# Half-partition DMA pieces issued one at a time, wider square folding in PSUM, and a new TensorE and VectorE issue order

A Trainium2 kernel in raw Bass, reviewed for correctness before it was run.

## The reference

~~~python
import numpy as np
import jax
import jax.numpy as jnp
def _softmax(x, axis=-1):
    return jax.nn.softmax(x, axis=axis)
def _gelu(x):
    return jax.nn.gelu(x, approximate=True)
def _silu(x):
    return jax.nn.silu(x)
def _sigmoid(x):
    return jax.nn.sigmoid(x)
def _layernorm(x, axis=-1, eps=1e-05):
    m = jnp.mean(x, axis=axis, keepdims=True)
    v = jnp.var(x, axis=axis, keepdims=True)
    return (x - m) / jnp.sqrt(v + eps)
def _scatter_add(tgt, idx, src, axis=0):
    return tgt.at[idx].add(src)
def _segment_sum(src, seg, n):
    return jax.ops.segment_sum(src, seg, n)
kernel_name = 'mk_xattn_ffn_d1_seqx_r2_c2380f'
def setup_inputs(seed: int=0):
    np.random.seed(seed)
    _w = jnp.asarray
    def _rec_inputs():
        import jax
        import jax.numpy as jnp
        _rk = jax.random.key(seed)
        x = -0.0003929 + 0.9999 * jax.random.normal(jax.random.fold_in(_rk, 1), (8, 512, 2048), jnp.float32)
        _lenS = 512 - jax.random.randint(jax.random.fold_in(_rk, 7), (8,), 0, max(1, 512 // 4) + 1, jnp.int32)
        _lenS2 = 512 - jax.random.randint(jax.random.fold_in(_rk, 8), (8,), 0, max(1, 512 // 4) + 1, jnp.int32)
        _ctx_4096P = jax.random.normal(jax.random.fold_in(_rk, 11), (8, 16, 2048), jnp.float32)
        _ctx_4096c = jax.random.dirichlet(jax.random.fold_in(_rk, 511), 0.3 * jnp.ones((16,), jnp.float32), (8, 512))
        _ctx_4096t = jnp.einsum('bsk,bkd->bsd', _ctx_4096c, _ctx_4096P)
        _ctx_4096t = _ctx_4096t * jax.lax.rsqrt(jnp.mean(jnp.square(_ctx_4096t)) + 1e-12) * 0.953939
        ctx_4096 = 2.81802e-05 + 1.00001 * (_ctx_4096t + 0.3 * jax.random.normal(jax.random.fold_in(_rk, 611), (8, 512, 2048), jnp.float32))
        return (x, ctx_4096)
    x, ctx_4096 = _rec_inputs()
    def _L0_xattn_setup():
        import jax, jax.numpy as jnp
        import numpy as np
        EMB_DIM = 256
        HEADS = 8
        key = jax.random.key(seed)
        kq, kk, kv = jax.random.split(key, 3)
        B, C, N = (8, EMB_DIM, 2048)
        q = jax.random.normal(kq, (B, C, N), dtype=jnp.float32)
        k = jax.random.normal(kk, (B, C, N), dtype=jnp.float32)
        v = jax.random.normal(kv, (B, C, N), dtype=jnp.float32)
        return {'q': q, 'k': k, 'v': v}
    _L0_xattn_all = _L0_xattn_setup()
    _L0_xattn_in = {k: v for k, v in _L0_xattn_all.items() if k in ()}
    del _L0_xattn_all
    def _L0_ffn_setup():
        import jax, jax.numpy as jnp
        import numpy as np
        LORA_SCALE = 16.0 / jnp.sqrt(16.0)
        TOP_K = 2
        key = jax.random.key(seed)
        k1, k2, k3, k4 = jax.random.split(key, 4)
        B_, S, D, O, E, R = (4, 1024, 2048, 2048, 4, 16)
        x = jax.random.normal(k1, (B_, S, D), dtype=jnp.float32)
        router_w = jax.random.normal(k2, (E, D), dtype=jnp.float32) * 0.02
        A = jax.random.normal(k3, (E, R, D), dtype=jnp.float32) * 0.02
        B = jax.random.normal(k4, (O,), dtype=jnp.float32)
        B = jax.random.normal(k4, (E, O, R), dtype=jnp.float32) * 0.02
        return {'x': x, 'router_w': router_w, 'A': A, 'B': B}
    _L0_ffn_all = _L0_ffn_setup()
    _L0_ffn_in = {k: v for k, v in _L0_ffn_all.items() if k in ('router_w', 'A', 'B')}
    del _L0_ffn_all
    return {'x': x, 'ctx_4096': ctx_4096, 'L0_ffn_router_w': _L0_ffn_in['router_w'], 'L0_ffn_A': _L0_ffn_in['A'], 'L0_ffn_B': _L0_ffn_in['B']}
def reference(x, ctx_4096, L0_ffn_router_w, L0_ffn_A, L0_ffn_B):
    import jax
    import jax.numpy as jnp
    def _L0_xattn_ref(q, k, v):
        import jax, jax.numpy as jnp
        import numpy as np
        EMB_DIM = 256
        HEADS = 8
        B, C, N = q.shape
        H = HEADS
        dh = C // H
        qh = q.transpose(0, 2, 1).reshape(B, N, H, dh)
        kh = k.transpose(0, 2, 1).reshape(B, N, H, dh)
        vh = v.transpose(0, 2, 1).reshape(B, N, H, dh)
        qh = jax.nn.softmax(qh, axis=3)
        kh = jax.nn.softmax(kh, axis=1)
        kvs = jnp.einsum('bnhd,bnhe->bhde', kh, vh)
        out = jnp.einsum('bnhd,bhde->bnhe', qh, kvs)
        return out.transpose(0, 2, 3, 1).reshape(B, C, N)
    def _L0_ffn_ref(x, router_w, A, B):
        import jax, jax.numpy as jnp
        import numpy as np
        LORA_SCALE = 16.0 / jnp.sqrt(16.0)
        TOP_K = 2
        D = x.shape[-1]
        flat = x.reshape(-1, D)
        logits = flat @ router_w.T
        topk_vals, topk_idx = jax.lax.top_k(logits, TOP_K)
        sparse = jnp.full_like(logits, -jnp.inf)
        rows = jnp.arange(logits.shape[0])[:, None]
        sparse = sparse.at[rows, topk_idx].set(topk_vals)
        gates = jax.nn.softmax(sparse, axis=-1)
        mid = jnp.einsum('tf,erf->ter', flat, A)
        all_deltas = jnp.einsum('ter,eor->teo', mid, B) * LORA_SCALE
        delta = jnp.einsum('te,teo->to', gates, all_deltas)
        return delta.reshape(*x.shape[:-1], -1)
    x = x + _L0_xattn_ref(_layernorm(x, axis=-1), ctx_4096, ctx_4096)
    x = x + _L0_ffn_ref(_layernorm(x, axis=-1), L0_ffn_router_w, L0_ffn_A, L0_ffn_B)
    return x
_drawn_inputs = setup_inputs
def setup_inputs(seed=0):
    import zlib
    import numpy as np
    out = dict(_drawn_inputs(seed))
    spreads = {}
    factors = {}
    for name, (base, spread) in spreads.items():
        noise = np.random.default_rng([zlib.crc32(name.encode()), seed]).standard_normal(out[name].shape)
        drawn = base * np.exp(spread * noise) if base else spread * noise
        out[name] = jnp.asarray(drawn.astype(out[name].dtype))
    for name, factor in factors.items():
        out[name] = (out[name] * factor).astype(out[name].dtype)
    return out
~~~

## The kernel before

This version passed the check below.

~~~python
from contextlib import ExitStack
import concourse.bass as bass
from concourse import mybir
P = 128
ALU = mybir.AluOpType
ACT = mybir.ActivationFunctionType
AX = mybir.AxisListType
F32 = mybir.dt.float32
F32R = mybir.dt.float32r
BF16 = mybir.dt.bfloat16
EPS = 1e-5
LORA_SCALE = 4.0
G = 4
CH = 4
NCH = G * CH
DH = 64
E = 4
R = 16
ER = E * R
NQ = ER + E + 1
COL_SUM = ER + E
COL_SQ = 72
COL_BEATS = 74
COL_RANK = COL_BEATS + 2 * E * E
COL_GREC = COL_RANK + E
COL_GSCALE = COL_GREC + 2
COL_MID = COL_GSCALE + 2
VW = P + 2
C_IDENT = 0
C_ONES = P
C_ORDER = 2 * P
C_HALF = 2 * P + 2 * E * E
C_WIDTH = C_HALF + 2
def after(eng, sem, value):
    if value > 0:
        eng.wait_ge(sem, value)
def xattn_lora_moe_kernel(nc, x, xt, ctxt, wt, bt, consts, out):
    N = x.shape[-1]
    NT = x.shape[0] * x.shape[1] // P
    NP = NT // 2
    W = N // G
    H2 = N // 2
    assert W == CH * P and N == NCH * P and P == 2 * DH and NT % 2 == 0
    x_rows = x.rearrange("b c n -> (b c) n")
    FIRST = -8
    LAST = 4 * (NT - 1) + 29
    with ExitStack() as stack:
        def sb(name, shape, dt=F32):
            return stack.enter_context(nc.sbuf_tensor(name, shape, dt))
        def bank(name, shape=(P, 512)):
            return stack.enter_context(nc.psum_tensor(name, list(shape), F32))
        def sem(name):
            return stack.enter_context(nc.semaphore(name))
        ctx_sb = sb("ctx_sb", [P, 4, NCH // 2, VW, 2])
        ek_sb = sb("ek_sb", [P, 2, NCH, P])
        x_sb = sb("x_sb", [P, 4, N])
        y_sb = sb("y_sb", [P, 8, NCH, P])
        attnT = sb("attnT", [P, 4, W])
        sq_a = sb("sq_a", [P, 2, H2])
        sq_b = sb("sq_b", [P, H2])
        sq_sum = sb("sq_sum", [P, 2, P])
        junk = sb("junk", [P, N], BF16)
        max_n = sb("max_n", [P, 2, P])
        kmax = sb("kmax", [P, 2])
        kmax_row = sb("kmax_row", [P, 2, P])
        kv_sb = sb("kv_sb", [P, 2, DH + 2])
        rden = sb("rden", [P, 2, CH])
        rz = sb("rz", [P, 2])
        bn_parts = sb("bn_parts", [P, 4, G, 6])
        bn_out = sb("bn_out", [P, 4, 2])
        x_sum = sb("x_sum", [P, 4])
        negmean1 = sb("negmean1", [P, 4])
        x_sq = sb("x_sq", [P, 4])
        var1e = sb("var1e", [P, 4])
        rstd1 = sb("rstd1", [P, 4])
        nbias1 = sb("nbias1", [P, 4])
        negmean2 = sb("negmean2", [P, 2])
        ex2 = sb("ex2", [P, 2])
        mean_sq = sb("mean_sq", [P, 2])
        var2e = sb("var2e", [P, 2])
        rstd2 = sb("rstd2", [P, 2])
        logits = sb("logits", [P, 2, E])
        lmax = sb("lmax", [P, 2])
        below_max = sb("below_max", [P, 2, E])
        beats_m = sb("beats_m", [P, 2, E, 2 * E])
        gexp = sb("gexp", [P, 2, E])
        gsel = sb("gsel", [P, 2, E])
        gsum = sb("gsum", [P, 2])
        gates = sb("gates", [P, 2, E])
        mid = sb("mid", [P, 2, 2 * ER])
        midT = sb("midT", [P, 2, 2 * P], F32R)
        cst = sb("cst", [P, C_WIDTH])
        w_sb = sb("w_sb", [P, NCH, NQ])
        w_mean = sb("w_mean", [P, ER + E])
        b_hi = sb("b_hi", [P, N], F32R)
        b_lo = sb("b_lo", [P, N], F32R)
        ident = cst[:, C_IDENT:C_IDENT + P]
        ones = cst[:, C_ONES:C_ONES + P]
        order_mask = cst[:, C_ORDER:C_ORDER + 2 * E * E]
        minus_half = cst[:, C_HALF:C_HALF + 1]
        b_rows = sq_a[:].rearrange("p h n -> p (h n)")
        kv_ps = [bank("kv_ps0"), bank("kv_ps1")]
        raw_ps = [bank("raw_ps0", (P, 2, 256)), bank("raw_ps1", (P, 2, 256))]
        num_ps = bank("num_ps", (P, 2, 512))
        delta_ps = [bank("delta_ps0"), bank("delta_ps1")]
        max_ps = num_ps[:, 0, 3 * P:4 * P]
        ctx_landed = [sem(f"ctx_landed{i}") for i in range(4)]
        x_landed = [sem(f"x_landed{i}") for i in range(4)]
        y_landed = [sem(f"y_landed{i}") for i in range(8)]
        out_stored = [sem(f"out_stored{i}") for i in range(8)]
        last_stored = sem("last_stored")
        cst_landed = sem("cst_landed")
        w_landed = sem("w_landed")
        b_landed = sem("b_landed")
        maxT_done = sem("maxT_done")
        kmaxT_done = sem("kmaxT_done")
        kv_done = sem("kv_done")
        num_done = sem("num_done")
        raw_done = sem("raw_done")
        sq_done = sem("sq_done")
        sq_folded = sem("sq_folded")
        sq_summed = sem("sq_summed")
        midT_done = sem("midT_done")
        delta_done = sem("delta_done")
        w_summed = sem("w_summed")
        tables_loaded = sem("tables_loaded")
        row_made = sem("row_made")
        x_summed = sem("x_summed")
        x_squared = sem("x_squared")
        ek_made = sem("ek_made")
        q_made = sem("q_made")
        sq_made = sem("sq_made")
        kv_copied = sem("kv_copied")
        gexp_made = sem("gexp_made")
        hi_made = sem("hi_made")
        w_mean_made = sem("w_mean_made")
        b_hi_made = sem("b_hi_made")
        max_made = sem("max_made")
        kmax_made = sem("kmax_made")
        bn_parts_made = sem("bn_parts_made")
        bn_made = sem("bn_made")
        negmean1_made = sem("negmean1_made")
        var1e_made = sem("var1e_made")
        nbias1_made = sem("nbias1_made")
        rz_made = sem("rz_made")
        rden_made = sem("rden_made")
        attn_made = sem("attn_made")
        out_made = sem("out_made")
        b_lo_made = sem("b_lo_made")
        negmean2_made = sem("negmean2_made")
        ex2_made = sem("ex2_made")
        w_centred = sem("w_centred")
        logits_made = sem("logits_made")
        lmax_made = sem("lmax_made")
        below_made = sem("below_made")
        beats_made = sem("beats_made")
        beats_masked = sem("beats_masked")
        rank_made = sem("rank_made")
        gsel_made = sem("gsel_made")
        gsum_made = sem("gsum_made")
        grec_made = sem("grec_made")
        gscale_made = sem("gscale_made")
        gates_made = sem("gates_made")
        mid_made = sem("mid_made")
        lo_made = sem("lo_made")
        kv_ones_made = sem("kv_ones_made")
        shifted = sem("shifted")
        x1_made = sem("x1_made")
        rstd1_made = sem("rstd1_made")
        mean_sq_made = sem("mean_sq_made")
        var2e_made = sem("var2e_made")
        rstd2_made = sem("rstd2_made")
        def tile_at(q, offset):
            t, g = divmod(q - offset, 4)
            return (t, g) if 0 <= t < NT else (None, g)
        def pair_at(q, offset):
            p, r = divmod(q - 4 - offset, 8)
            return p if r == 0 and 0 <= p < NP else None
        def delta_at(q):
            p, i = divmod(q - 21, 8)
            return (p, i) if 0 <= p < NP else (None, i)
        def chunks(g):
            return slice(g * CH, (g + 1) * CH)
        def cols(g):
            return slice(g * W, (g + 1) * W)
        def pair_slots(p):
            return slice(2 * (p % 4), 2 * (p % 4) + 2)
        block = stack.enter_context(nc.Block())
        @block.sync
        def _(sp):
            PIECES = 2
            CP = NCH // 2 // PIECES
            XW = N // PIECES
            YC = NCH // PIECES
            def load_ctx(t, k):
                c = slice(k * CP, (k + 1) * CP)
                sp.dma_start(ctx_sb[:, t % 4, c, :, :].rearrange("p a c b -> p a (c b)"),
                             ctxt[t][:, c, :, :].rearrange("p a c b -> p a (c b)")).then_inc(ctx_landed[t % 4], 16)
            def load_x(t, k):
                c = slice(k * XW, (k + 1) * XW)
                sp.dma_start(x_sb[:, t % 4, c], x_rows[t * P:(t + 1) * P, c]).then_inc(x_landed[t % 4], 16)
            def load_y(t, k):
                c = slice(k * YC, (k + 1) * YC)
                sp.dma_start(y_sb[:, t % 8, c, :], xt[t][:, c, :]).then_inc(y_landed[t % 8], 16)
            def store(t, k):
                c = slice(k * YC, (k + 1) * YC)
                sp.dma_start(out[t, :, c, :].rearrange("p j c -> p (j c)"),
                             y_sb[:, t % 8, c, :].rearrange("p j c -> p (j c)")).then_inc(out_stored[t % 8], 16)
            def store_last(i):
                c = slice(2 * i, 2 * i + 2)
                sp.dma_start(out[NT - 2:NT, :, c, :].rearrange("t p j c -> p t (j c)"),
                             y_sb[:, pair_slots(NP - 1), c, :].rearrange("p t j c -> p t (j c)")
                             ).then_inc(last_stored, 16)
            def whole(load, t):
                for k in range(PIECES):
                    load(t, k)
            def quarters_done(q, offset):
                return min(q - offset + 1, 4 * NT)
            sp.dma_start(cst[:], consts).then_inc(cst_landed, 16)
            whole(load_ctx, 0)
            whole(load_x, 0)
            whole(load_ctx, 1)
            sp.dma_start(w_sb[:], wt).then_inc(w_landed, 16)
            whole(load_x, 1)
            whole(load_ctx, 2)
            whole(load_y, 0)
            sp.dma_start(b_rows, bt).then_inc(b_landed, 16)
            whole(load_y, 1)
            whole(load_x, 2)
            whole(load_ctx, 3)
            STEP = 4 // PIECES
            for q in range(0, 4 * NT + 28, STEP):
                last = q + STEP - 1
                p, r = divmod(q - 26, 8)
                if 0 <= p < NP - 1:
                    t, k = 2 * p + r // STEP % 2, r // (2 * STEP)
                    after(sp, raw_done, quarters_done(q - 1, 7))
                    sp.wait_ge(out_made, 8 * p + 8 // PIECES * (k + 1))
                    store(t, k)
                t, r = divmod(q + 10, 4)
                if 3 <= t < NT:
                    after(sp, num_done, 4 * (t - 4) + r + STEP)
                    load_x(t, r // STEP)
                t, r = divmod(q, 4)
                if 2 <= t < NT:
                    after(sp, raw_done, quarters_done(q, 7))
                    if t >= 8:
                        sp.wait_ge(out_stored[t % 8], 16 * PIECES * (t // 8))
                    load_y(t, r // STEP)
                t, r = divmod(q + 16, 4)
                if t < NT:
                    sp.wait_ge(kv_done, 4 * (t - 4) + r + STEP)
                    load_ctx(t, r // STEP)
            for i in range(8):
                sp.wait_ge(out_made, 8 * (NP - 1) + i + 1)
                store_last(i)
            for k in range(8):
                uses = len(range(k, NT - 2, 8))
                sp.wait_ge(out_stored[k], 16 * PIECES * uses)
            sp.wait_ge(last_stored, 16 * 8)
        @block.gpsimd
        def _(pool):
            def shift(t, g):
                if t is None:
                    return
                if g == 0:
                    pool.wait_ge(row_made, t + 1)
                after(pool, kv_done, 4 * (t - 2) + g + 1)
                pool.tensor_tensor(ek_sb[:, t % 2, chunks(g), :].rearrange("p (a b) c -> p a b c", b=2),
                                   ctx_sb[:, t % 4, 2 * g:2 * g + 2, 1:P + 1, :].rearrange("p a c b -> p a b c"),
                                   kmax_row[:, t % 2, :].unsqueeze(1).unsqueeze(1).to_broadcast([P, 2, 2, P]),
                                   ALU.subtract).then_inc(shifted, 1)
            def add_x(t, g):
                if t is None:
                    return
                if g == 0:
                    pool.wait_ge(y_landed[t % 8], 32 * (t // 8 + 1))
                pool.wait_ge(attn_made, 4 * t + g + 1)
                y = y_sb[:, t % 8, chunks(g), :].rearrange("p j c -> p (j c)")
                pool.tensor_tensor(y, attnT[:, g, :], y, ALU.add).then_inc(x1_made, 1)
            def root1(q):
                t, g = tile_at(q, 0)
                if t is None or g:
                    return
                i = t % 4
                pool.wait_ge(var1e_made, t + 1)
                pool.tensor_tensor(rstd1[:, i:i + 1], var1e[:, i:i + 1], minus_half, ALU.pow).then_inc(rstd1_made, 1)
            def root2(q):
                p = pair_at(q, 13)
                if p is None:
                    return
                pool.wait_ge(negmean2_made, p + 1)
                pool.tensor_tensor(mean_sq[:], negmean2[:], negmean2[:], ALU.mult).then_inc(mean_sq_made, 1)
                pool.wait_ge(ex2_made, p + 1)
                pool.wait_ge(mean_sq_made, p + 1)
                pool.tensor_tensor(var2e[:], ex2[:], mean_sq[:], ALU.subtract).then_inc(var2e_made, 1)
                pool.wait_ge(var2e_made, p + 1)
                pool.tensor_tensor(rstd2[:], var2e[:], minus_half.to_broadcast([P, 2]),
                                   ALU.pow).then_inc(rstd2_made, 1)
            pool.memset(kv_sb[:], 1.0).then_inc(kv_ones_made, 1)
            pool.wait_ge(cst_landed, 16)
            for q in range(FIRST, LAST + 1):
                root1(q)
                shift(*tile_at(q, -3))
                root2(q)
                add_x(*tile_at(q, 5))
        @block.tensor
        def _(pe):
            def turn_max(q):
                t, g = tile_at(q, -4)
                if t is None or g:
                    return
                pe.wait_ge(max_made, 4 * t + 4)
                after(pe, attn_made, 4 * (t - 3) + 3)
                pe.transpose(max_ps, max_n[:, t % 2, :], ident).then_inc(maxT_done, 1)
            def spread_kmax(q):
                t, g = tile_at(q, -3)
                if t is None or g:
                    return
                pe.wait_ge(kmax_made, t + 1)
                after(pe, kv_copied, t - 1)
                pe.transpose(kv_ps[t % 2][:, P:2 * P], kmax[:, t % 2:t % 2 + 1].to_broadcast([P, P]),
                             ident).then_inc(kmaxT_done, 1)
            def kv(t, g):
                if t is None:
                    return
                if g == 0:
                    after(pe, kv_copied, t - 1)
                    after(pe, sq_summed, min(t - 2, NT))
                if g % 2 == 0:
                    pe.wait_ge(ek_made, 2 * t + g // 2 + 1)
                for j in range(g * CH, (g + 1) * CH):
                    for h in range(2):
                        d = slice(h * DH, (h + 1) * DH)
                        v = slice(h * (DH + 1), (h + 1) * (DH + 1))
                        mm = pe.matmul(kv_ps[t % 2][d, h:h + DH + 1], ek_sb[:, t % 2, j, d],
                                       ctx_sb[:, t % 4, j // 2, v, j % 2],
                                       start=(j == 0), stop=(j == NCH - 1), skip_group_check=True)
                mm.then_inc(kv_done, 1)
            def numerator(t, g):
                if t is None:
                    return
                if g == 0:
                    pe.wait_ge(kv_copied, t + 1)
                    pe.wait_ge(kmax_made, min(t + 3, NT))
                if g % 2 == 0:
                    pe.wait_ge(q_made, 2 * t + g // 2 + 1)
                after(pe, attn_made, 4 * t + g)
                for j in range(CH):
                    c = g * CH + j
                    for h in range(2):
                        d = slice(h * DH, (h + 1) * DH)
                        for half in range(2):
                            n = slice(half * DH, (half + 1) * DH)
                            mm = pe.matmul(num_ps[n, h, j * (DH + 1):(j + 1) * (DH + 1)],
                                           x_sb[d, t % 4, c * P + half * DH:c * P + (half + 1) * DH],
                                           kv_sb[d, t % 2, 0:DH + 1], start=True, stop=True, skip_group_check=True)
                mm.then_inc(num_done, 1)
            def project(t, g):
                if t is None:
                    return
                p, odd = divmod(t, 2)
                if g == 0:
                    after(pe, lo_made, p - 1)
                    if t == 0:
                        pe.wait_ge(w_centred, 1)
                pe.wait_ge(x1_made, 4 * t + g + 1)
                for j in range(g * CH, (g + 1) * CH):
                    for half in range(2):
                        c = slice(half * DH, (half + 1) * DH)
                        mm = pe.matmul(raw_ps[p % 2][c, odd, 0:NQ], y_sb[:, t % 8, j, c], w_sb[:, j, :],
                                       start=(odd == 0 and j == 0), stop=(j == NCH - 1), skip_group_check=True)
                mm.then_inc(raw_done, 1)
            def fold_squares(q):
                t, g = tile_at(q, 10)
                if t is None or g:
                    return
                pe.wait_ge(sq_made, 2 * t + 2)
                after(pe, kv_copied, min(t + 2, NT))
                after(pe, row_made, min(t + 4, NT))
                for k in range(NCH // 4):
                    for s in range(4):
                        sq = sq_b if k >= 2 else sq_a[:, t % 2, :]
                        at = (4 * k + s) % 8 * P
                        mm = pe.matmul(kv_ps[(t + 1) % 2][32 * s:32 * s + 32, 2 * P:3 * P], ones[:, 0:32],
                                       sq[:, at:at + P], start=(k == 0), stop=(k == 3), skip_group_check=True)
                mm.then_inc(sq_folded, 1)
            def sum_squares(q):
                t, g = tile_at(q, 12)
                if t is None or g:
                    return
                p, odd = divmod(t, 2)
                pe.wait_ge(sq_summed, t + 1)
                pe.matmul(raw_ps[p % 2][:, odd, COL_SQ:COL_SQ + 2], sq_sum[:, t % 2, :], ones[:, 0:2],
                          start=False, stop=True, skip_group_check=True).then_inc(sq_done, 1)
            def turn_mid(q):
                p = pair_at(q, 15)
                if p is None:
                    return
                pe.wait_ge(mid_made, 2 * p + 2)
                for d in range(2):
                    pe.transpose(raw_ps[p % 2][:, d, COL_MID:COL_MID + P], mid[:, d, :], ident).then_inc(midT_done, 1)
            def delta(p, i):
                if p is None:
                    return
                if i == 0:
                    pe.wait_ge(lo_made, p + 1)
                    if p == 0:
                        pe.wait_ge(b_hi_made, 1)
                        pe.wait_ge(b_lo_made, 4)
                after(pe, out_made, 8 * p + i - 1)
                for k in range(2):
                    j = 2 * i + k
                    to = delta_ps[i % 2][:, k * 2 * P:(k + 1) * 2 * P]
                    pe.matmul(to, b_hi[:, j * P:(j + 1) * P], midT[:, p % 2, :], start=True, stop=False)
                    mm = pe.matmul(to, b_lo[:, j * P:(j + 1) * P], midT[:, p % 2, :], start=False, stop=True)
                mm.then_inc(delta_done, 1)
            def sum_w():
                pe.wait_ge(w_landed, 16)
                for j in range(NCH):
                    mm = pe.matmul(raw_ps[1][:, 0, 0:NQ], ones, w_sb[:, j, :], start=(j == 0), stop=(j == NCH - 1))
                mm.then_inc(w_summed, 1)
            pe.wait_ge(cst_landed, 16)
            for _ in range(40):
                pe.transpose(raw_ps[0][:, 0, 0:P], ident, ident)
            for q in range(FIRST, LAST + 1):
                delta(*delta_at(q))
                turn_max(q)
                sum_squares(q)
                if q == 1:
                    sum_w()
                numerator(*tile_at(q, 5))
                spread_kmax(q)
                kv(*tile_at(q, 0))
                project(*tile_at(q, 7))
                fold_squares(q)
                turn_mid(q)
        @block.scalar
        def _(act):
            def spread_row(t):
                if not 0 <= t < NT:
                    return
                act.wait_ge(kmaxT_done, t + 1)
                after(act, shifted, 4 * (t - 1))
                act.activation(kmax_row[:, t % 2, :], kv_ps[t % 2][:, P:2 * P], ACT.Copy).then_inc(row_made, 1)
            def sum_x(t):
                if not 0 <= t < NT or t % 2 == 0:
                    return
                act.wait_ge(x_landed[t % 4], 32 * (t // 4 + 1))
                after(act, x_squared, t // 2)
                act.activation(junk[:], x_sb[:, t % 4, :], ACT.Copy,
                               accum_out=x_sum[:, t % 4:t % 4 + 1]).then_inc(x_summed, 1)
            def square_x(t):
                if not 0 <= t < NT or t % 2 == 0:
                    return
                act.wait_ge(negmean1_made, t // 2 + 1)
                act.activation(junk[:], x_sb[:, t % 4, :], ACT.Square, bias=negmean1[:, t % 4:t % 4 + 1],
                               accum_out=x_sq[:, t % 4:t % 4 + 1]).then_inc(x_squared, 1)
            def keys(t, h):
                if not 0 <= t < NT:
                    return
                act.wait_ge(shifted, 4 * t + 2 * h + 2)
                k = ek_sb[:, t % 2, 8 * h:8 * h + 8, :].rearrange("p j c -> p (j c)")
                act.activation(k, k, ACT.Exp).then_inc(ek_made, 1)
            def queries(t, h):
                if not 0 <= t < NT:
                    return
                act.wait_ge(nbias1_made, t + 1)
                half = x_sb[:, t % 4, h * H2:(h + 1) * H2]
                act.activation(half, half, ACT.Exp, bias=nbias1[:, t % 4:t % 4 + 1],
                               scale=rstd1[:, t % 4:t % 4 + 1]).then_inc(q_made, 1)
            def square_x1(t, h):
                if not 0 <= t < NT:
                    return
                act.wait_ge(x1_made, 4 * t + 2 * h + 2)
                after(act, sq_folded, t if h else t - 1)
                if t == 0 and h == 0:
                    act.wait_ge(b_lo_made, 4)
                to = sq_b[:] if h else sq_a[:, t % 2, :]
                act.activation(to, y_sb[:, t % 8, 8 * h:8 * h + 8, :].rearrange("p j c -> p (j c)"),
                               ACT.Square).then_inc(sq_made, 1)
            def copy_kv(t):
                if not 0 <= t < NT:
                    return
                act.wait_ge(rz_made, 2 * t + 2)
                after(act, num_done, 4 * (t - 1))
                if t == 0:
                    act.wait_ge(kv_ones_made, 1)
                act.activation(kv_sb[:, t % 2, 0:DH], kv_ps[t % 2][:, 1:DH + 1], ACT.Copy,
                               scale=rz[:, t % 2:t % 2 + 1]).then_inc(kv_copied, 1)
            def copy_squares(t):
                if not 0 <= t < NT:
                    return
                act.wait_ge(sq_folded, t + 1)
                after(act, sq_done, t - 1)
                act.activation(sq_sum[:, t % 2, :], kv_ps[(t + 1) % 2][:, 2 * P:3 * P], ACT.Copy,
                               scale=1.0 / 32.0).then_inc(sq_summed, 1)
            def gate_exp(q):
                p = pair_at(q, 14)
                if p is None:
                    return
                act.wait_ge(rstd2_made, p + 1)
                act.wait_ge(below_made, p + 1)
                for d in range(2):
                    act.activation(gexp[:, d, :], below_max[:, d, :], ACT.Exp,
                                   scale=rstd2[:, d:d + 1]).then_inc(gexp_made, 1)
            def mid_high(q):
                p = pair_at(q, 16)
                if p is None:
                    return
                act.wait_ge(midT_done, 2 * p + 2)
                after(act, delta_done, 8 * (p - 1))
                act.activation(midT[:, p % 2, :].rearrange("p (d c) -> p d c", d=2),
                               raw_ps[p % 2][:, :, COL_MID:COL_MID + P], ACT.Copy).then_inc(hi_made, 1)
            act.wait_ge(cst_landed, 16)
            act.activation(junk[:, 0:P], ident, ACT.Exp).then_inc(tables_loaded, 1)
            act.wait_ge(tables_loaded, 1)
            for q in range(FIRST, LAST + 1):
                T, r = divmod(q, 4)
                if r == 0:
                    mid_high(q)
                    square_x1(T - 2, 0)
                    copy_kv(T - 1)
                    sum_x(T + 1)
                if r == 1:
                    keys(T, 1)
                    spread_row(T + 1)
                    square_x1(T - 2, 1)
                    queries(T - 1, 1)
                if r == 2:
                    gate_exp(q)
                    square_x(T + 1)
                if r == 3:
                    copy_squares(T - 2)
                    keys(T + 1, 0)
                    queries(T, 0)
                if q == 2:
                    act.wait_ge(w_summed, 1)
                    act.activation(w_mean[:], raw_ps[1][:, 0, 0:ER + E], ACT.Copy,
                                   scale=1.0 / N).then_inc(w_mean_made, 1)
                if q == 0:
                    act.wait_ge(b_landed, 16)
                    act.activation(b_hi[:], b_rows, ACT.Copy).then_inc(b_hi_made, 1)
        @block.vector
        def _(dve):
            def max_part(t, g):
                if t is None:
                    return
                if g == 0:
                    dve.wait_ge(ctx_landed[t % 4], 32 * (t // 4 + 1))
                    after(dve, maxT_done, t - 1)
                c = slice(g * 32, (g + 1) * 32)
                dve.tensor_reduce(max_n[:, t % 2, c], ctx_sb[:, t % 4, :, 1 + g * 32:33 + g * 32, :].rearrange("p a c b -> p c a b"), AX.XY,
                                  ALU.max).then_inc(max_made, 1)
            def max_whole(q):
                t, g = tile_at(q, -4)
                if t is None or g:
                    return
                dve.wait_ge(maxT_done, t + 1)
                after(dve, num_done, 4 * (t - 3) + 4)
                after(dve, kmaxT_done, t - 1)
                dve.tensor_reduce(kmax[:, t % 2:t % 2 + 1], max_ps, AX.X, ALU.max).then_inc(kmax_made, 1)
            def bn_part(t, g):
                if t is None or t % 2:
                    return
                if g == 0:
                    dve.wait_ge(x_landed[t % 4], 32 * (t // 4 + 1))
                dve.bn_stats(bn_parts[:, t % 4, g, :], x_sb[:, t % 4, cols(g)]).then_inc(bn_parts_made, 1)
            def ln1_mean(q):
                t, g = tile_at(q, -3)
                if t is None or g or t % 2 == 0:
                    return
                dve.wait_ge(x_summed, t // 2 + 1)
                dve.tensor_scalar(negmean1[:, t % 4:t % 4 + 1], x_sum[:, t % 4:t % 4 + 1], -1.0 / N, None,
                                  ALU.mult).then_inc(negmean1_made, 1)
            def ln1_var(q):
                t, g = tile_at(q, -1)
                if t is None or g:
                    return
                i = t % 4
                if t % 2:
                    dve.wait_ge(x_squared, t // 2 + 1)
                    dve.tensor_scalar(var1e[:, i:i + 1], x_sq[:, i:i + 1], 1.0 / N, EPS, ALU.mult,
                                      ALU.add).then_inc(var1e_made, 1)
                else:
                    dve.wait_ge(bn_parts_made, 2 * t + 4)
                    dve.bn_aggr(bn_out[:, i, :], bn_parts[:, i, :, :].rearrange("p g s -> p (g s)")).then_inc(bn_made, 1)
                    dve.wait_ge(bn_made, t // 2 + 1)
                    dve.tensor_scalar(var1e[:, i:i + 1], bn_out[:, i, 1:2], EPS, None, ALU.add).then_inc(var1e_made, 1)
            def ln1_bias(q):
                t, g = tile_at(q, 1)
                if t is None or g:
                    return
                i = t % 4
                dve.wait_ge(rstd1_made, t + 1)
                if t % 2:
                    dve.tensor_scalar(nbias1[:, i:i + 1], negmean1[:, i:i + 1], rstd1[:, i:i + 1], None,
                                      ALU.mult).then_inc(nbias1_made, 1)
                else:
                    dve.tensor_scalar(nbias1[:, i:i + 1], bn_out[:, i, 0:1], rstd1[:, i:i + 1], -1.0, ALU.mult,
                                      ALU.mult).then_inc(nbias1_made, 1)
            def kv_recip(q):
                t, g = tile_at(q, 4)
                if t is None or g:
                    return
                dve.wait_ge(kv_done, 4 * t + 4)
                after(dve, kv_copied, t - 1)
                for h in range(2):
                    d = slice(h * DH, (h + 1) * DH)
                    den = h * (DH + 1)
                    dve.reciprocal(rz[d, t % 2:t % 2 + 1], kv_ps[t % 2][d, den:den + 1]).then_inc(rz_made, 1)
            heads = num_ps[:, :, 0:4 * (DH + 1)].rearrange("p b (k w) -> p b k w", w=DH + 1)
            def normalise(t, g):
                if t is None:
                    return
                dve.wait_ge(num_done, 4 * t + g + 1)
                dve.reciprocal(rden[:], heads[:, :, :, DH]).then_inc(rden_made, 1)
                dve.wait_ge(rden_made, 4 * t + g + 1)
                after(dve, x1_made, 4 * (t - 1) + g + 1)
                dve.tensor_tensor(attnT[:, g, :].rearrange("p (k b d) -> p b k d", b=2, d=DH),
                                  heads[:, :, :, 0:DH], rden[:].unsqueeze(3).to_broadcast([P, 2, CH, DH]),
                                  ALU.mult).then_inc(attn_made, 1)
            def add_delta(p, i):
                if p is None:
                    return
                dve.wait_ge(delta_done, 8 * p + i + 1)
                y = y_sb[:, pair_slots(p), 2 * i:2 * i + 2, :]
                dve.tensor_tensor(y, delta_ps[i % 2][:].rearrange("p (j t c) -> p t j c", j=2, t=2), y,
                                  ALU.add).then_inc(out_made, 1)
            def gate_centre(p):
                raw = raw_ps[p % 2]
                dve.wait_ge(raw_done, 8 * p + 8)
                dve.wait_ge(sq_done, 2 * p + 2)
                dve.tensor_scalar(negmean2[:], raw[:, :, COL_SUM], -1.0 / N, None, ALU.mult).then_inc(negmean2_made, 1)
                dve.tensor_scalar(ex2[:], raw[:, :, COL_SQ], 1.0 / N, EPS, ALU.mult, ALU.add).then_inc(ex2_made, 1)
            def gate_logits(p):
                lg = raw_ps[p % 2][:, :, ER:ER + E]
                dve.wait_ge(raw_done, 8 * p + 8)
                dve.tensor_copy(logits[:], lg).then_inc(logits_made, 1)
                dve.tensor_reduce(lmax[:], lg, AX.X, ALU.max).then_inc(lmax_made, 1)
            def gate_below(p):
                dve.wait_ge(lmax_made, p + 1)
                dve.tensor_tensor(below_max[:], raw_ps[p % 2][:, :, ER:ER + E],
                                  lmax[:].unsqueeze(2).to_broadcast([P, 2, E]), ALU.subtract).then_inc(below_made, 1)
            def centre_weights():
                dve.wait_ge(w_mean_made, 1)
                w = w_sb[:, :, 0:ER + E]
                dve.tensor_tensor(w, w, w_mean[:].unsqueeze(1).to_broadcast([P, NCH, ER + E]),
                                  ALU.subtract).then_inc(w_centred, 1)
            def beats(p):
                return raw_ps[p % 2][:, :, COL_BEATS:COL_BEATS + 2 * E * E].rearrange("p t (i j) -> p t i j", i=E)
            def gate_beats(p, part):
                dve.wait_ge(logits_made, p + 1)
                them = raw_ps[p % 2][:, :, ER:ER + E].unsqueeze(2).to_broadcast([P, 2, E, E])
                it = logits[:].unsqueeze(3).to_broadcast([P, 2, E, E])
                dve.tensor_tensor(beats(p)[:, :, :, part * E:(part + 1) * E], them, it,
                                  ALU.is_ge if part else ALU.is_gt).then_inc(beats_made, 1)
            def gate_mask(p):
                dve.wait_ge(beats_made, 2 * p + 2)
                dve.tensor_tensor(beats_m[:].rearrange("p t i j -> p t (i j)"),
                                  raw_ps[p % 2][:, :, COL_BEATS:COL_BEATS + 2 * E * E],
                                  order_mask.unsqueeze(1).to_broadcast([P, 2, 2 * E * E]),
                                  ALU.mult).then_inc(beats_masked, 1)
            def rank(p):
                return raw_ps[p % 2][:, :, COL_RANK:COL_RANK + E]
            def gate_rank(p):
                dve.wait_ge(beats_masked, p + 1)
                dve.tensor_reduce(rank(p), beats_m[:], AX.X, ALU.add).then_inc(rank_made, 1)
            def gate_select(p):
                dve.wait_ge(rank_made, p + 1)
                dve.wait_ge(gexp_made, 2 * p + 2)
                dve.scalar_tensor_tensor(out=gsel[:], in0=rank(p), scalar=2.0, in1=gexp[:], op0=ALU.is_lt,
                                         op1=ALU.mult).then_inc(gsel_made, 1)
            def gate_sum(p):
                dve.wait_ge(gsel_made, p + 1)
                dve.tensor_reduce(gsum[:], gsel[:], AX.X, ALU.add).then_inc(gsum_made, 1)
            def gate_scale(p):
                grec = raw_ps[p % 2][:, :, COL_GREC]
                gscale = raw_ps[p % 2][:, :, COL_GSCALE]
                dve.wait_ge(gsum_made, p + 1)
                dve.reciprocal(grec, gsum[:]).then_inc(grec_made, 1)
                dve.wait_ge(grec_made, p + 1)
                dve.scalar_tensor_tensor(out=gscale, in0=grec, scalar=LORA_SCALE, in1=rstd2[:], op0=ALU.mult,
                                         op1=ALU.mult).then_inc(gscale_made, 1)
                dve.wait_ge(gscale_made, p + 1)
                dve.tensor_tensor(gates[:], gscale.unsqueeze(2).to_broadcast([P, 2, E]), gsel[:],
                                  ALU.mult).then_inc(gates_made, 1)
            def gate_mid(p):
                dve.wait_ge(gates_made, p + 1)
                after(dve, midT_done, 2 * p)
                for d in range(2):
                    dve.tensor_tensor(
                        mid[:, d, :].rearrange("p (k e r) -> p k e r", k=2, e=E),
                        raw_ps[p % 2][:, d, 0:ER].rearrange("p (e r) -> p e r", e=E).unsqueeze(1)
                        .to_broadcast([P, 2, E, R]),
                        gates[:, d, :].unsqueeze(1).unsqueeze(3).to_broadcast([P, 2, E, R]),
                        ALU.mult).then_inc(mid_made, 1)
            def mid_low(q):
                p = pair_at(q, 16)
                if p is None:
                    return
                dve.wait_ge(hi_made, p + 1)
                rows = slice(ER, 2 * ER)
                low = midT[rows, p % 2, :].rearrange("p (d c) -> p d c", d=2)
                dve.tensor_tensor(low, raw_ps[p % 2][rows, :, COL_MID:COL_MID + P], low.bitcast(F32),
                                  ALU.subtract).then_inc(lo_made, 1)
            for q in range(FIRST, LAST + 1):
                early = q < 0
                if early:
                    max_whole(q)
                a, b, c = pair_at(q, 13), pair_at(q, 14), pair_at(q, 15)
                if b is not None:
                    gate_beats(b, 0)
                if c is not None:
                    gate_mid(c)
                max_part(*tile_at(q, -8))
                kv_recip(q)
                if a is not None:
                    gate_centre(a)
                if b is not None:
                    gate_beats(b, 1)
                    gate_mask(b)
                mid_low(q)
                bn_part(*tile_at(q, -5))
                add_delta(*delta_at(q))
                if a is not None:
                    gate_logits(a)
                if b is not None:
                    gate_rank(b)
                if not early:
                    max_whole(q)
                normalise(*tile_at(q, 5))
                if a is not None:
                    gate_below(a)
                if b is not None:
                    gate_select(b)
                    gate_sum(b)
                    gate_scale(b)
                ln1_mean(q)
                ln1_var(q)
                ln1_bias(q)
                if q == 4:
                    centre_weights()
                if 0 <= q < 4:
                    if q == 0:
                        dve.wait_ge(b_hi_made, 1)
                    dve.tensor_tensor(b_lo[:, cols(q)], b_rows[:, cols(q)], b_hi[:, cols(q)].bitcast(F32),
                                      ALU.subtract).then_inc(b_lo_made, 1)
_INS = ["x", "ctx_4096", "L0_ffn_router_w", "L0_ffn_A", "L0_ffn_B"]
def _layout(x, ctx, router_w, A, B):
    import numpy as np
    nb, c, n = x.shape
    nt = nb * c // P
    def turned(a):
        return np.asarray(a).reshape(nt, P, NCH, P).transpose(0, 3, 2, 1)
    ctxt = np.ones((nt, P, NCH // 2, VW, 2), np.float32)
    ctxt[..., 1:P + 1, :] = turned(ctx).reshape(nt, P, NCH // 2, 2, P).transpose(0, 1, 2, 4, 3)
    wt = np.ones((P, NCH, NQ), np.float32)
    wt[..., 0:ER] = np.asarray(A).reshape(ER, NCH, P).transpose(2, 1, 0)
    wt[..., ER:ER + E] = np.asarray(router_w).reshape(E, NCH, P).transpose(2, 1, 0)
    b = np.asarray(B).transpose(0, 2, 1).reshape(ER, n)
    bt = np.concatenate([b, b], axis=0)
    consts = np.zeros((P, C_WIDTH), np.float32)
    consts[:, C_IDENT:C_IDENT + P] = np.eye(P, dtype=np.float32)
    consts[:, C_ONES:C_ONES + P] = 1.0
    order = np.zeros((E, 2 * E), np.float32)
    for e in range(E):
        order[e, e + 1:E] = 1.0
        order[e, E:E + e] = 1.0
    consts[:, C_ORDER:C_ORDER + 2 * E * E] = order.reshape(-1)
    consts[:, C_HALF:C_HALF + 2] = -0.5
    return {"x": x, "xt": turned(x), "ctxt": ctxt, "wt": wt, "bt": bt, "consts": consts}
def kernel(**inputs):
    import numpy as np
    import concourse.bacc as _bacc
    from concourse import mybir as _mybir
    from concourse.bass_utils import run_bass_kernel_spmd as _run
    nc = _bacc.Bacc("TRN2", target_bir_lowering=False, num_devices=1)
    laid = _layout(*[np.ascontiguousarray(inputs[name]) for name in _INS])
    arrays, args = {}, []
    for name, a in laid.items():
        a = np.ascontiguousarray(a)
        arrays[f"in_{name}_dram"] = a
        args.append(nc.dram_tensor(f"in_{name}_dram", a.shape, _mybir.dt.from_np(a.dtype), kind="ExternalInput").ap())
    shape = laid["xt"].shape
    args.append(nc.dram_tensor("out_0_dram", shape, _mybir.dt.float32, kind="ExternalOutput").ap())
    xattn_lora_moe_kernel(nc, *args)
    r = _run(nc, [arrays], core_ids=[0])
    turned = np.asarray(r.results[0]["out_0_dram"]).reshape(shape)
    return np.ascontiguousarray(turned.transpose(0, 3, 2, 1)).reshape(inputs["x"].shape)
~~~

## The change

The change spreads memory traffic more evenly. Each tile load, and each tile store except those of the last pair, becomes four pieces (two column halves by two 64-partition halves). In steady state, SP issues a piece only after the previous piece of the same stream has landed. The LayerNorm square sum uses eight matmuls per tile instead of sixteen: four 384-column matmuls and four 128-column ones, leaving three partial blocks that `sum_squares` adds. TensorE alternates its order of work between even and odd steps, and VectorE takes each delta block one step later.

~~~diff
--- before.py
+++ after.py
@@ -57,9 +57,9 @@
         y_sb = sb("y_sb", [P, 8, NCH, P])
         attnT = sb("attnT", [P, 4, W])
         sq_a = sb("sq_a", [P, 2, H2])
         sq_b = sb("sq_b", [P, H2])
-        sq_sum = sb("sq_sum", [P, 2, P])
+        sq_sum = sb("sq_sum", [P, 2, 3, P])
         junk = sb("junk", [P, N], BF16)
         max_n = sb("max_n", [P, 2, P])
         kmax = sb("kmax", [P, 2])
         kmax_row = sb("kmax_row", [P, 2, P])
@@ -187,34 +187,39 @@
             return slice(2 * (p % 4), 2 * (p % 4) + 2)
         block = stack.enter_context(nc.Block())
         @block.sync
         def _(sp):
-            PIECES = 2
-            CP = NCH // 2 // PIECES
-            XW = N // PIECES
-            YC = NCH // PIECES
-            def load_ctx(t, k):
+            XW = N // 2
+            CP = NCH // 4
+            YC = NCH // 2
+            def rows(part):
+                return slice(part * DH, (part + 1) * DH)
+            def load_ctx(t, k, part):
                 c = slice(k * CP, (k + 1) * CP)
-                sp.dma_start(ctx_sb[:, t % 4, c, :, :].rearrange("p a c b -> p a (c b)"),
-                             ctxt[t][:, c, :, :].rearrange("p a c b -> p a (c b)")).then_inc(ctx_landed[t % 4], 16)
-            def load_x(t, k):
+                sp.dma_start(ctx_sb[rows(part), t % 4, c, :, :].rearrange("p a c b -> p a (c b)"),
+                             ctxt[t][rows(part), c, :, :].rearrange("p a c b -> p a (c b)")
+                             ).then_inc(ctx_landed[t % 4], 16)
+            def load_x(t, k, part):
                 c = slice(k * XW, (k + 1) * XW)
-                sp.dma_start(x_sb[:, t % 4, c], x_rows[t * P:(t + 1) * P, c]).then_inc(x_landed[t % 4], 16)
-            def load_y(t, k):
+                sp.dma_start(x_sb[rows(part), t % 4, c], x_rows[t * P + part * DH:t * P + (part + 1) * DH, c]
+                             ).then_inc(x_landed[t % 4], 16)
+            def load_y(t, k, part):
                 c = slice(k * YC, (k + 1) * YC)
-                sp.dma_start(y_sb[:, t % 8, c, :], xt[t][:, c, :]).then_inc(y_landed[t % 8], 16)
-            def store(t, k):
+                sp.dma_start(y_sb[rows(part), t % 8, c, :], xt[t][rows(part), c, :]).then_inc(y_landed[t % 8], 16)
+            def store(t, k, part):
                 c = slice(k * YC, (k + 1) * YC)
-                sp.dma_start(out[t, :, c, :].rearrange("p j c -> p (j c)"),
-                             y_sb[:, t % 8, c, :].rearrange("p j c -> p (j c)")).then_inc(out_stored[t % 8], 16)
+                sp.dma_start(out[t, rows(part), c, :].rearrange("p j c -> p (j c)"),
+                             y_sb[rows(part), t % 8, c, :].rearrange("p j c -> p (j c)")
+                             ).then_inc(out_stored[t % 8], 16)
             def store_last(i):
                 c = slice(2 * i, 2 * i + 2)
                 sp.dma_start(out[NT - 2:NT, :, c, :].rearrange("t p j c -> p t (j c)"),
                              y_sb[:, pair_slots(NP - 1), c, :].rearrange("p t j c -> p t (j c)")
                              ).then_inc(last_stored, 16)
             def whole(load, t):
-                for k in range(PIECES):
-                    load(t, k)
+                for k in range(2):
+                    for part in range(2):
+                        load(t, k, part)
             def quarters_done(q, offset):
                 return min(q - offset + 1, 4 * NT)
             sp.dma_start(cst[:], consts).then_inc(cst_landed, 16)
             whole(load_ctx, 0)
@@ -227,37 +232,45 @@
             sp.dma_start(b_rows, bt).then_inc(b_landed, 16)
             whole(load_y, 1)
             whole(load_x, 2)
             whole(load_ctx, 3)
-            STEP = 4 // PIECES
-            for q in range(0, 4 * NT + 28, STEP):
-                last = q + STEP - 1
-                p, r = divmod(q - 26, 8)
+            ctx_piece = x_piece = xt_piece = out_piece = (cst_landed, 16)
+            for q in range(0, 4 * NT + 28):
+                part = q % 2
+                p, r = divmod(q - part - 26, 8)
                 if 0 <= p < NP - 1:
-                    t, k = 2 * p + r // STEP % 2, r // (2 * STEP)
-                    after(sp, raw_done, quarters_done(q - 1, 7))
-                    sp.wait_ge(out_made, 8 * p + 8 // PIECES * (k + 1))
-                    store(t, k)
-                t, r = divmod(q + 10, 4)
+                    t, k = 2 * p + r // 2 % 2, r // 4
+                    sp.wait_ge(out_made, 8 * p + 4 * (k + 1))
+                    after(sp, *out_piece)
+                    store(t, k, part)
+                    out_piece = (out_stored[t % 8], 64 * (t // 8) + 32 * k + 16 * part + 16)
+                t, r = divmod(q - part + 10, 4)
                 if 3 <= t < NT:
-                    after(sp, num_done, 4 * (t - 4) + r + STEP)
-                    load_x(t, r // STEP)
-                t, r = divmod(q, 4)
+                    after(sp, num_done, 4 * (t - 4) + r + 2)
+                    after(sp, num_done, quarters_done(q, 5))
+                    after(sp, *x_piece)
+                    load_x(t, r // 2, part)
+                    x_piece = (x_landed[t % 4], 64 * (t // 4) + 16 * r + 16 * part + 16)
+                t, r = divmod(q - part, 4)
                 if 2 <= t < NT:
-                    after(sp, raw_done, quarters_done(q, 7))
                     if t >= 8:
-                        sp.wait_ge(out_stored[t % 8], 16 * PIECES * (t // 8))
-                    load_y(t, r // STEP)
-                t, r = divmod(q + 16, 4)
-                if t < NT:
-                    sp.wait_ge(kv_done, 4 * (t - 4) + r + STEP)
-                    load_ctx(t, r // STEP)
+                        sp.wait_ge(out_stored[t % 8], 64 * (t // 8))
+                    after(sp, *xt_piece)
+                    load_y(t, r // 2, part)
+                    xt_piece = (y_landed[t % 8], 64 * (t // 8) + 16 * r + 16 * part + 16)
+                t, r = divmod(q - part + 14, 4)
+                if 4 <= t < NT:
+                    sp.wait_ge(kv_done, 4 * (t - 4) + r + 2)
+                    after(sp, kv_done, quarters_done(q, 0))
+                    after(sp, *ctx_piece)
+                    load_ctx(t, r // 2, part)
+                    ctx_piece = (ctx_landed[t % 4], 64 * (t // 4) + 16 * r + 16 * part + 16)
             for i in range(8):
                 sp.wait_ge(out_made, 8 * (NP - 1) + i + 1)
                 store_last(i)
             for k in range(8):
                 uses = len(range(k, NT - 2, 8))
-                sp.wait_ge(out_stored[k], 16 * PIECES * uses)
+                sp.wait_ge(out_stored[k], 64 * uses)
             sp.wait_ge(last_stored, 16 * 8)
         @block.gpsimd
         def _(pool):
             def shift(t, g):
@@ -273,9 +286,9 @@
             def add_x(t, g):
                 if t is None:
                     return
                 if g == 0:
-                    pool.wait_ge(y_landed[t % 8], 32 * (t // 8 + 1))
+                    pool.wait_ge(y_landed[t % 8], 64 * (t // 8 + 1))
                 pool.wait_ge(attn_made, 4 * t + g + 1)
                 y = y_sb[:, t % 8, chunks(g), :].rearrange("p j c -> p (j c)")
                 pool.tensor_tensor(y, attnT[:, g, :], y, ALU.add).then_inc(x1_made, 1)
             def root1(q):
@@ -377,23 +390,30 @@
                     return
                 pe.wait_ge(sq_made, 2 * t + 2)
                 after(pe, kv_copied, min(t + 2, NT))
                 after(pe, row_made, min(t + 4, NT))
-                for k in range(NCH // 4):
-                    for s in range(4):
-                        sq = sq_b if k >= 2 else sq_a[:, t % 2, :]
-                        at = (4 * k + s) % 8 * P
-                        mm = pe.matmul(kv_ps[(t + 1) % 2][32 * s:32 * s + 32, 2 * P:3 * P], ones[:, 0:32],
-                                       sq[:, at:at + P], start=(k == 0), stop=(k == 3), skip_group_check=True)
+                to = kv_ps[(t + 1) % 2]
+                for s in range(4):
+                    sq = sq_b[:] if s >= 2 else sq_a[:, t % 2, :]
+                    at = s % 2 * 3 * P
+                    pe.matmul(to[32 * s:32 * s + 32, P:4 * P], ones[:, 0:32], sq[:, at:at + 3 * P],
+                              start=True, stop=False, skip_group_check=True)
+                for s in range(4):
+                    sq = sq_b[:] if s >= 2 else sq_a[:, t % 2, :]
+                    at = (6 + s % 2) * P
+                    mm = pe.matmul(to[32 * s:32 * s + 32, P:2 * P], ones[:, 0:32], sq[:, at:at + P],
+                                   start=False, stop=True, skip_group_check=True)
                 mm.then_inc(sq_folded, 1)
             def sum_squares(q):
                 t, g = tile_at(q, 12)
                 if t is None or g:
                     return
                 p, odd = divmod(t, 2)
                 pe.wait_ge(sq_summed, t + 1)
-                pe.matmul(raw_ps[p % 2][:, odd, COL_SQ:COL_SQ + 2], sq_sum[:, t % 2, :], ones[:, 0:2],
-                          start=False, stop=True, skip_group_check=True).then_inc(sq_done, 1)
+                for k in range(3):
+                    mm = pe.matmul(raw_ps[p % 2][:, odd, COL_SQ:COL_SQ + 2], sq_sum[:, t % 2, k, :], ones[:, 0:2],
+                                   start=False, stop=(k == 2), skip_group_check=True)
+                mm.then_inc(sq_done, 1)
             def turn_mid(q):
                 p = pair_at(q, 15)
                 if p is None:
                     return
@@ -423,19 +443,25 @@
             pe.wait_ge(cst_landed, 16)
             for _ in range(40):
                 pe.transpose(raw_ps[0][:, 0, 0:P], ident, ident)
             for q in range(FIRST, LAST + 1):
-                delta(*delta_at(q))
-                turn_max(q)
-                sum_squares(q)
-                if q == 1:
-                    sum_w()
-                numerator(*tile_at(q, 5))
-                spread_kmax(q)
-                kv(*tile_at(q, 0))
-                project(*tile_at(q, 7))
-                fold_squares(q)
-                turn_mid(q)
+                if q % 2 == 0:
+                    delta(*delta_at(q))
+                    turn_max(q)
+                    sum_squares(q)
+                    fold_squares(q)
+                    numerator(*tile_at(q, 5))
+                    kv(*tile_at(q, 0))
+                    project(*tile_at(q, 7))
+                else:
+                    project(*tile_at(q, 7))
+                    kv(*tile_at(q, 0))
+                    spread_kmax(q)
+                    numerator(*tile_at(q, 5))
+                    turn_mid(q)
+                    if q == 1:
+                        sum_w()
+                    delta(*delta_at(q))
         @block.scalar
         def _(act):
             def spread_row(t):
                 if not 0 <= t < NT:
@@ -445,9 +471,9 @@
                 act.activation(kmax_row[:, t % 2, :], kv_ps[t % 2][:, P:2 * P], ACT.Copy).then_inc(row_made, 1)
             def sum_x(t):
                 if not 0 <= t < NT or t % 2 == 0:
                     return
-                act.wait_ge(x_landed[t % 4], 32 * (t // 4 + 1))
+                act.wait_ge(x_landed[t % 4], 64 * (t // 4 + 1))
                 after(act, x_squared, t // 2)
                 act.activation(junk[:], x_sb[:, t % 4, :], ACT.Copy,
                                accum_out=x_sum[:, t % 4:t % 4 + 1]).then_inc(x_summed, 1)
             def square_x(t):
@@ -492,9 +518,9 @@
                 if not 0 <= t < NT:
                     return
                 act.wait_ge(sq_folded, t + 1)
                 after(act, sq_done, t - 1)
-                act.activation(sq_sum[:, t % 2, :], kv_ps[(t + 1) % 2][:, 2 * P:3 * P], ACT.Copy,
+                act.activation(sq_sum[:, t % 2, :, :].rearrange("p k c -> p (k c)"), kv_ps[(t + 1) % 2][:, P:4 * P], ACT.Copy,
                                scale=1.0 / 32.0).then_inc(sq_summed, 1)
             def gate_exp(q):
                 p = pair_at(q, 14)
                 if p is None:
@@ -546,9 +572,9 @@
             def max_part(t, g):
                 if t is None:
                     return
                 if g == 0:
-                    dve.wait_ge(ctx_landed[t % 4], 32 * (t // 4 + 1))
+                    dve.wait_ge(ctx_landed[t % 4], 64 * (t // 4 + 1))
                     after(dve, maxT_done, t - 1)
                 c = slice(g * 32, (g + 1) * 32)
                 dve.tensor_reduce(max_n[:, t % 2, c], ctx_sb[:, t % 4, :, 1 + g * 32:33 + g * 32, :].rearrange("p a c b -> p c a b"), AX.XY,
                                   ALU.max).then_inc(max_made, 1)
@@ -563,9 +589,9 @@
             def bn_part(t, g):
                 if t is None or t % 2:
                     return
                 if g == 0:
-                    dve.wait_ge(x_landed[t % 4], 32 * (t // 4 + 1))
+                    dve.wait_ge(x_landed[t % 4], 64 * (t // 4 + 1))
                 dve.bn_stats(bn_parts[:, t % 4, g, :], x_sb[:, t % 4, cols(g)]).then_inc(bn_parts_made, 1)
             def ln1_mean(q):
                 t, g = tile_at(q, -3)
                 if t is None or g or t % 2 == 0:
@@ -721,9 +747,9 @@
                     gate_beats(b, 1)
                     gate_mask(b)
                 mid_low(q)
                 bn_part(*tile_at(q, -5))
-                add_delta(*delta_at(q))
+                add_delta(*delta_at(q - 1))
                 if a is not None:
                     gate_logits(a)
                 if b is not None:
                     gate_rank(b)
~~~

## The check

The check is the build for the chip, then a run in the instruction-level simulator with its race detector on. The run must end, and the outputs must be finite and agree with the reference within bounds. The ways it can end:

A. it passes
B. a data race: two accesses to the same memory (SBUF, PSUM or DRAM) that nothing orders, a PSUM bank conflict among them
C. a semaphore race: a wait that different increments can meet, or an increment or clear that is not ordered with a wait and can change what the wait sees
D. deadlock or hang: instructions wait on each other for ever, whether the build finds the cycle, the simulator stops, or the run times out
E. NaN or inf turns up in an output or on the way
F. wrong values: finite, but they differ from the reference by more than the check allows
G. a read of memory that was never written or still holds another tile's data, or an access out of bounds
H. the build refuses the kernel: no space, an operand or instruction that the hardware rules do not allow, or a check of the builder such as low-precision accumulation
I. the chip stops the program with an error

## The review, before the run

Numbers used: NT = 32, NP = 16, q runs from -8 to 153.

**kv_ps, the riskiest buffer.** `fold_squares(t)` now writes `to[..., P:4 * P]` in bank (t+1)%2. That covers columns P:2P, where `spread_kmax` puts its row.
- The last row in that bank is tile t+3, written at q = 4t+9. The fold at q = 4t+10 waits `after(pe, row_made, min(t + 4, NT))`, so ScalarE has read it.
- The fold's `start=True` clears written-bits in the bank. `after(pe, kv_copied, min(t + 2, NT))` shows that kv of tile t+1 is finished and copied. kv(t+3,0) opens only after `sq_summed` reaches t+1.
- The next row there, tile t+5 at q = 4t+17, comes after that kv wait in PE order.
- At the tail, kv no longer guards fold(31) against copy_squares(29). sum_squares(29) at q = 128 waits `sq_summed` and precedes q = 134.

**Fold arithmetic.** s = 0 and 1 take chunks 0–2 and 3–5 of `sq_a`, then chunks 6 and 7. s = 2 and 3 do the same in `sq_b`. All sixteen chunks are counted once.
- Each s owns one 32-partition quadrant, so one group's start does not clear another's bits. The PSUM page of the Trainium skill gives that bank-by-quadrant rule.
- The second loop accumulates on bits set by the first.
- Columns 2P:4P end on `stop=False`. The same skill page says the last flag has no observable effect, and the group check is skipped. This is the place that deserves the least trust.

**sum_squares.** Three `start=False` matmuls write COL_SQ. The bits there were cleared by project(2p, j=0) on both partition halves, so k = 0 overwrites and k = 1, 2 add. `sq_done` still rises once per tile, and `sq_sum` reuse is held by `after(act, sq_done, t - 1)`.

**Landing semaphores.** Each tile gives 4 × 16 = 64. All four consumer waits changed from 32 to 64: `max_part`, `bn_part`, `sum_x` and `add_x`.
- The chain values, such as `64 * (t // 4) + 16 * r + 16 * part + 16`, give 16, 32, 48, 64 for r in {0, 2}.
- Each chain wait precedes the next issue on its stream, so no later piece can fill an earlier count.
- The initial unchained loads are waited on only at their full total.
- Slots 0–5 store four tiles and slots 6–7 store three. The final `64 * uses` matches.

**Buffer reuse by DMA.**
- ctx: half k overwrites chunks read by kv(t-4) g = 2k and 2k+1, and the wait is kv_done ≥ 4(t-4)+r+2.
- x: the same shape with num_done.
- y: the `raw_done` wait is gone from `load_y`. For t ≥ 8, `out_stored >= 64 * (t // 8)` follows out_made, delta_done, the gates and raw_done. For t < 8 the slot is fresh.
- Stores: k = 0 needs add_delta i = 0..3, and `8 * p + 4 * (k + 1)` is that count.

**Deadlock.** SP at q waits for kv and numerator of PE step q, and for out_made of DVE step q-1 or earlier.
- Before its numerator, PE at q waits only on DVE and ACT up to q-1 and Pool up to q-2. The moved fold needs ACT q-1.
- Consumers use earlier SP steps: max_part(t) at 4t-8 needs SP 4t-11, bn_part at 4t-5 needs 4t-7, add_x at 4t+5 needs 4t+3.
- load_y(8) at q = 32 follows the last store of tile 0 at q = 31.
- delta(p,i) at PE 21+8p+i needs add_delta index 8p+i-2, now DVE 20+8p+i. The last add_delta falls at q = 149.
- The parity split drops nothing: turn_max, fold and sum_squares occur at even q, and spread_kmax and turn_mid at odd q.

**Other banks.** delta_ps alternation still waits `out_made`. turn_max still precedes numerator(t-3,3) at the same step. raw_ps reuse still waits `lo_made`.

**Space and shapes.** SBUF comes to about 205,000 bytes per partition, below the roughly 208 KiB that the skill's SBUF page calls usable. Moving width 384 fits one bank, and the slice ends (6P and 8P) stay within 1024 columns.

Chances: A 89, B 3, C 2, D 2, E 0.5, F 1.5, G 0.5, H 1, I 0.5.

Forecast: A

## The result

The version passed the check. It also gave the right result on a Trainium2 chip.

## Why

**The widened fold in `kv_ps`.** `fold_squares(t)` writes `to[..., P:4 * P]` in bank (t+1)%2. The range now includes columns P:2P, where `spread_kmax` puts its row.

- Tile t+3 put a row in that bank at q = 4t+9. The fold at q = 4t+10 first runs `after(pe, row_made, min(t + 4, NT))`, so ScalarE has copied that row. The wait was there before the change; now it protects the row's data too.
- `after(pe, kv_copied, min(t + 2, NT))` places the fold after the copy of tile t+1, so the bank holds no open kv sum. kv(t+3,0) at q = 4t+12 waits on `sq_summed`, so the next sums begin after `copy_squares` has read.

A row wait one tile shorter would not itself cover the read of that row. The order would then rest on `sq_made`, which `square_x1(t, 1)` raises after `spread_row(t + 3)` in ScalarE's issue order (not run).

**The two passes of the fold.** The first loop opens 384 columns per quadrant with `start=True`. The second adds 128 more columns with `start=False`. Each `s` has its own 32-partition quadrant. By the PSUM page of the Trainium skill, a start clears written-bits over the bank in the quadrants it writes, so the four groups do not disturb one another.

Chunks 0 to 5 of each square half enter in the first loop, and chunks 6 and 7 in the second. With `start=True` in the second loop, block P:2P would be overwritten and chunks 0 and 3 of each half lost, which is 4 of 16 (not run). Columns 2P:4P end on `stop=False`; the simulator and the chip both accepted that.

**The three adds in `sum_squares`.** All use `start=False` on COL_SQ. The pair's first two `project` matmuls, j = 0 of the even tile, one per partition half, clear the bank's bits in both halves and write only columns 0:69. The first of the three adds therefore overwrites and the next two accumulate. `mm.then_inc(sq_done, 1)` follows the last, so the count per tile stays one.

**Landing counts.** A tile is now four pieces of 16. The four consumers `max_part`, `bn_part`, `sum_x` and `add_x` all wait for multiples of 64. One left at 32 could start on half a tile (not run).

Chain values run 16, 32, 48, 64 within a tile, and each is waited on before the stream's next issue. The first chained piece on a semaphore that unchained loads filled is also safe. `load_ctx(4)` waits on `kv_done` and `load_x(4)` on `num_done`, and both imply that the earlier 64 was seen. `load_y(8)` waits on `out_stored`, which implies the same.

**Reuse of `y_sb`.** The `raw_done` waits are gone from loads and stores. `sp.wait_ge(out_stored[t % 8], 64 * (t // 8))` stood there before, at 32 per tile, and for loads now carries the reuse alone. It follows `out_made`, which follows `delta_done`, the gates, `raw_done` and `sq_done`. Every earlier reader of the slot is behind that chain.

**No cycle.** SP at step q waits for kv and numerator of TensorE at step q. Those need loads that SP issued at earlier steps: 4t-11 for ctx read at 4t-8, and 4t-7 for x read at 4t-5. On odd steps `delta` now comes last on TensorE, and `add_delta(*delta_at(q - 1))` moves VectorE one step later. The `delta` wait now points to an `add_delta` one step back, where it was two, and the last `add_delta` is at q = 149 of 153.

**Not settled.** No run leaves out a single wait, so which ones are needed, and which only pace the traffic, is not shown. No timing is shown, so whether traffic became smoother is open.

## On a chip

A simulator pass leaves open whether the chip's written-bits behave as simulated for columns that never see a `stop=True` and for groups that share a bank across quadrants. The PSUM page of the Trainium skill gives measurements that support both uses, and the right result on the chip agrees with them; nothing shown measures speed.

## The review in hindsight

The forecast was right. The deciding step was the `kv_ps` trace: it noticed that P:2P now overlaps the row of `spread_kmax`, placed the last row at q = 4t+9 and the fold at 4t+10, and closed the gap with `after(pe, row_made, min(t + 4, NT))`. The step count for SP against TensorE closed the deadlock question in the same way.

Two small gaps remain. The review says "the `raw_done` wait is gone from `load_y`" but does not mention that the store lost its `raw_done` wait as well; `out_made` covers that. It also says "The initial unchained loads are waited on only at their full total" without showing that this total is reached before the first chained piece on the same semaphore is issued. The `kv_done`, `num_done` and `out_stored` waits show it. The place it trusted least, `stop=False` on 2P:4P, held in both runs.

## What to carry to other kernels

When a transfer is cut into more pieces, recompute every wait on its semaphore, the final drain included, and check that pieces sharing a semaphore cannot fill each other's counts. When a PSUM write is widened, list every other user of the new columns, and of their bank in the same quadrants, and find the wait that orders each one. A `start` clears written-bits over the bank in the quadrants it writes, so follow the start flags of a split accumulation quadrant by quadrant. When issue order moves on one engine, recount the steps of every engine that waits on it.
